# A change to a kernel

A Trainium2 kernel in raw Bass. Each change is traced through the code before it is run; then its result is given, and at the end why.

## The inputs

From the reference program:

~~~python
kernel_name = 'mk_sandwich_d1_jaxref_r8_4e29d8'
~~~

The reference program's inputs, by name, type and shape:

~~~text
L0_attn_x: float32 [16, 512, 128]
L0_attn_ln_w: float32 [4, 128]
L0_attn_ln_b: float32 [4, 128]
L0_attn_log_dt: float32 [4, 128]
L0_attn_A_re_log: float32 [4, 128, 32]
L0_attn_A_im: float32 [4, 128, 32]
L0_attn_C_re: float32 [4, 128, 32]
L0_attn_C_im: float32 [4, 128, 32]
L0_attn_D_skip: float32 [4, 128]
L0_attn_W_out: float32 [4, 256, 128]
L0_attn_b_out: float32 [4, 256]
L0_ffn_w1: float32 [8, 512, 128]
L0_ffn_w2: float32 [8, 128, 256]
L0_ffn_router_w: float32 [8, 128]
~~~

## The kernel

This version passes the check below. Parts that the changes do not touch are left out, as marked.

~~~python
import concourse.bass as bass
from concourse import mybir
from contextlib import ExitStack
P = 128
NL, H, N = 4, 128, 32
B, L = 16, 512
J = L // P
TILES = J * B
CHUNK = 16
CHUNKS = TILES // CHUNK
PART = 8
NORMS = TILES // PART
QUADS = TILES // 4
DVE_TILES = 1
FIRST_DVE_TILES = 2
NORMS_BEFORE = QUADS * (4 - FIRST_DVE_TILES) + (NL - 1) * QUADS * (4 - DVE_TILES)
PAIRS = [range(q, q + 2) for q in range(0, QUADS, 2)]
UNITS = [range(q, q + 2) for q in range(0, QUADS - 2, 2)] + [range(QUADS - 2, QUADS - 1), range(QUADS - 1, QUADS)]
E, I = 8, 256
CHOICES = ((0, 12), (12, 24), (36, 20), (56, 8))
LAST_QUADS = [(first + n) // 4 - 1 for first, n in CHOICES]
CHOICE_OF = [c for c, (_, n) in enumerate(CHOICES) for _ in range(n // 4)]
MOST_CHOICE = max(n for _, n in CHOICES)
DENSE = (3, 14, 15)
DENSE_CHOICES = [CHOICE_OF[q] for q in DENSE]
SEGMENTS = ((0, 12), (16, 20), (36, 20))
SEGS = len(SEGMENTS)
MOST = max(n for _, n in SEGMENTS)
XP = 2 * P
XTS = [(2 * P * tiles + E * (XP - 1)) // XP for _, tiles in SEGMENTS]
FIRSTS = [sum(XTS[:g]) for g in range(SEGS)]
EXPERT_TILES = sum(XTS)
MOST_X = max(XTS)
UNROLL = 4
RING = 4
DENSE_PAIRS = 2 * len(DENSE)
DENSE_STEPS = E * DENSE_PAIRS
H_AT = {q: q + 4 for q in range(QUADS)}
H_AT[14], H_AT[15] = 17, 18
COPY_LAG = 11
CHOOSE_AT, COUNT_AT, PLACE_AT = (14, 20, 25), (15, 21), (16, 22)
LAST_STEPS = QUADS + COPY_LAG
IN_QUADS = 27
AT_LOGITS = 3
NA, NB = 16, 32
GROUP = 4
GROUPS = H // GROUP
SLOTS = 12
TOEP_SLOTS = SLOTS + 3
WORK_SLOTS = 8
HALF_LOADED = (16, 18, 20, 22, 24, 26, 28, 30)
BAND = 32
Z2_BY_DVE = 2
GATHERED = [q for q in range(QUADS) if q not in DENSE]
WEIGHT_STEPS = (19, 20)
SUM_GROUP, TURN_GROUP, BIAS_LAG = 5, 9, 11
KPAD = 128
PARTS_OF_H = 4
H_WITH_COPIES = [range(0, 3), range(3, 4), range(4, 5), range(5, 6), range(6, 7), range(7, 8), range(8, 9), range(9, 10), range(10, 16)]
KROW = KPAD + L
EPS = 1e-5
F32 = mybir.dt.float32
F16 = mybir.dt.float16
BF16 = mybir.dt.bfloat16
I32 = mybir.dt.int32
U32 = mybir.dt.uint32
ALU = mybir.AluOpType
ACT = mybir.ActivationFunctionType
AX = mybir.AxisListType
TWO_PI = 6.283185307179586
TWO_PI_HI = 6.28125
TWO_PI_LO = TWO_PI - TWO_PI_HI
Z_SCALE = 1024.0
K_SCALE = 8192.0
W_SCALE = 256.0
ROUND = 12582912.0
ROOT_SEED = 1597463007.0
PI = 3.1415925
TURN = 6.283185
def toep_landed(layer, g):
    users = range(g % TOEP_SLOTS, GROUPS, TOEP_SLOTS)
    loads = [2 if user in HALF_LOADED else 1 for user in users]
    return (layer * sum(loads) + sum(loads[:g // TOEP_SLOTS + 1])) * 16
class Steps:
    def __init__(self, eng, sem, base=0):
        self.eng, self.sem, self.base, self.n = eng, sem, base, 0
    def done(self, ins):
        ins.then_inc(self.sem, 1)
        self.n += 1
    def after(self):
        self.eng.wait_ge(self.sem, self.base + self.n)
EARLY = 4
LATE = 4
BEFORE = 2 * E * len([q for q in DENSE if 4 * q < SEGMENTS[1][0]])
AFTER = BEFORE + EXPERT_TILES
STEPS = EXPERT_TILES + DENSE_STEPS
LOOPED = BEFORE + 8
TURNS = (AFTER - 6 - LOOPED) // UNROLL + 1
TURNS_WOVEN = 7
BURST = 3
GATHER_SEMS = 6
SUM_AT = {3: 60, 0: 62, 1: 66, 2: 72, 4: 80, 5: 86, 6: 90, 7: 96, 8: 102, 9: 108, 10: 114, 11: 118, 14: 122, 12: 124, 15: 126,
          13: 128}
PLACES_AT, GATE_AT, CHOICE_AT, LEADS_AT, EXP_AT, GATES_AT = (0, 2), 2, (16, 18), 20, 52, 56
NORM_GROUPS = ((0, 16), (16, 20), (36, 12), (56, 8), (48, 8))
MOMENTS_AT = (74, 104, 120, 126, 128)
ROOT_AT = (76, 106, 122, 128, 130)
SHIFT_AT = (78, 108, 124, 130, 132)
NORM_AT = {0: 80, 1: 82, 2: 84, 3: 86, 4: 110, 5: 112, 6: 114, 7: 116, 8: 118, 9: 126, 10: 128, 11: 130, 14: 132, 15: 132,
           12: 134, 13: 134}
NORM_ORDER = list(NORM_AT)
assert sorted(NORM_ORDER) == sorted(SUM_AT) == list(range(QUADS))
LAST_CYCLE = max(NORM_AT.values()) + 2
class Step:
    def __init__(self, at, turn=None):
        self.at, self.turn = at, turn
    def __add__(self, d):
        return Step(self.at + d, self.turn)
    def div(self, d, per_turn=UNROLL):
        there = self.at // d
        return there if self.turn is None else self.turn * (per_turn // d) + there
    @property
    def n(self):
        return self.div(1)
    @property
    def pair(self):
        return self.div(2)
    @property
    def is_sorted(self):
        return BEFORE <= self.at < AFTER
    @property
    def tile(self):
        return (self + -BEFORE).n
    @property
    def tile_pair(self):
        return (self + -BEFORE).pair
    @property
    def dense(self):
        return 0 <= self.at < STEPS and not self.is_sorted
    @property
    def dense_no(self):
        return self.at if self.at < BEFORE else self.at - EXPERT_TILES
    @property
    def dense_at(self):
        quad, rest = divmod(self.dense_no, 2 * E)
        return rest // 2, 2 * quad + rest % 2
    @property
    def is_step(self):
        return 0 <= self.at < STEPS
def two(s, is_one):
    return [s + d for d in range(2) if is_one(s + d)]
def cycles(eng, cycle, turns, last):
    for s in range(0, LOOPED, 2):
        cycle(Step(s))
    with eng.Fori(0, turns) as i:
        for s in range(LOOPED, LOOPED + UNROLL, 2):
            cycle(Step(s, i))
    for s in range(LOOPED + turns * UNROLL, last + 1, 2):
        cycle(Step(s))
def build(nc, x, a_re_log, a_im, c_re, c_im, log_dt, d_skip, ln_w, ln_b, w_out, b_rows, w1, w2, router, out):
    kd = nc.dram_tensor("kernels_dram", [NL, H, KROW, 2], F16)
    z_sorted = [nc.dram_tensor(f"z_sorted{g}", [(XTS[g] + XTS[g] % 2) * XP, H], F32) for g in range(SEGS)]
    y_sorted = [nc.dram_tensor(f"y_sorted{g}", [XTS[g] * XP, H], F32) for g in range(SEGS)]
    ctx = ExitStack()
    with ctx:
        def sb(name, shape):
            return ctx.enter_context(nc.sbuf_tensor(name, shape, F32))
        def sem(name):
            return ctx.enter_context(nc.semaphore(name))
        psum = ctx.enter_context(nc.psum_tensor("bank", [P, 8, 512], F32))
# ... lines 171 to 200 left out
        one = sb("one", [P, 1])
# ... lines 202 to 211 left out
        def gate_of(q):
            return psum[:, q % 2 * 2:q % 2 * 2 + 2, :].rearrange("p b (t n) -> p (b t) n", t=2)[:, :, H:2 * H]
        def value_of(q):
            return psum[:, q % 2 * 2:q % 2 * 2 + 2, :].rearrange("p b (t n) -> p (b t) n", t=2)[:, :, 0:H]
        def counts_bank(c):
            return bank[(6, 7, 0)[c]]
        def all_tiles(buf):
            return buf[:, :, :].rearrange("p c t -> p (c t)")
        def tiles_of(buf, quads):
            return buf[:, :, :].rearrange("p c t -> p (c t)")[:, quads[0] * 4:(quads[-1] + 1) * 4]
# ... lines 222 to 226 left out
        def big(buf, at, n):
            return buf[:, at:at + H * n].rearrange("p (h n) -> p h n", h=H)
# ... lines 229 to 256 left out
        at = [0]
        def part(n, *dims):
            piece = toep_flat[:, at[0]:at[0] + n]
            at[0] += n
            return piece
# ... lines 262 to 267 left out
        WE = 2 * I
# ... lines 269 to 289 left out
        at[0] = -(-at[0] // 4) * 4
# ... lines 291 to 301 left out
        def y_psum(s):
            return bank[6 + s.at // 2 % 2][:, s.at % 2 * 2 * H:(s.at % 2 + 1) * 2 * H]
        def y_of(k, t, n=1):
            if t // 4 in DENSE:
                at_d = DENSE.index(t // 4) * 4 + t % 4
                return dense_sum[:, at_d:at_d + n, :]
            c, at_c = divmod(t, CHUNK)
            buf, at_t = (z_tok, ybuf)[c // 2], c % 2 * 2 * CHUNK + k * CHUNK + at_c
            return buf[:, at_t:at_t + n, :]
# ... lines 311 to 318 left out
        s_yw, s_yfull = sem("y_weighted"), sem("y_biased")
# ... lines 320 to 334 left out
        s_var, s_rstd = sem("ln_var"), sem("ln_rstd")
        s_up, s_down = sem("upper_band_copied"), sem("lower_band_copied")
        s_toep = [sem(f"toep_loaded{s}") for s in range(TOEP_SLOTS)]
        s_z, s_conv, s_y = sem("z_ready"), sem("conv_done"), sem("y_ready")
        s_yT, s_gelu, s_w, s_glu_in = sem("yT_done"), sem("gelu_done"), sem("w_done"), sem("glu_in")
# ... lines 340 to 362 left out
        def toep_slot(g):
            s = g % TOEP_SLOTS
            if s < SLOTS:
                return toep16[:, s]
            return glu16[:, s - SLOTS] if s < SLOTS + 2 else toep_last[:, :, :].bitcast(F16).rearrange("p g (l k) -> p g l k", k=2)
        def toep_words(g):
            s = g % TOEP_SLOTS
            if s < SLOTS:
                return toep[:, s]
            if s < SLOTS + 2:
                return glu_work[:].rearrange("p a b n -> p (a b n)").rearrange("p (s g l) -> p s g l", s=2, g=GROUP)[:, s - SLOTS]
            return toep_last[:, :, :]
        def copy_up(g):
            t = toep_words(g)
            return t[0:BAND, :, 2 * BAND:L], t[BAND:2 * BAND, :, BAND:L - BAND]
        def copy_down(g):
            t = toep_words(g)
            return t[3 * BAND:P, :, 0:L - BAND], t[2 * BAND:3 * BAND, :, BAND:L]
        block = ctx.enter_context(nc.Block())
        @block.sync
        def _(sp):
# ... lines 384 to 405 left out
            def load_group(layer, g):
                s = g % TOEP_SLOTS
                if g == TOEP_SLOTS:
                    sp.wait_ge(s_z, (layer + 1) * QUADS)
                    sp.dma_start(k_row, bass.AP(kd, layer * (H * KROW * 2) + KPAD * 2, [[KROW * 2, P], [1, 2 * L]])
                                 .bitcast(F32)).then_inc(s_k_row, 16)
                    sp.dma_start(wo, bass.AP(w_out.tensor, layer * (2 * H), [[NL * 2 * H, P], [1, 2 * H]])).then_inc(s_wo_in, 16)
                    sp.dma_start(b_rest[0], bass.AP(b_rows.tensor, layer * (2 * H), [[0, 3], [1, 2 * H]])).then_inc(s_brow, 16)
                last_user = g - TOEP_SLOTS if g >= TOEP_SLOTS else max(range(s, GROUPS, TOEP_SLOTS)) - GROUPS
                if SLOTS <= g < SLOTS + 2 and not (isinstance(layer, int) and layer == 0):
                    sp.wait_ge(s_hadd, layer * QUADS)
                    if g == SLOTS:
                        sp.dma_start(w_cur[:, :], bass.AP(ln_w.tensor, layer * H, [[0, P], [1, H]])).then_inc(s_w_in, 16)
                elif g >= TOEP_SLOTS or not (isinstance(layer, int) and layer == 0):
                    sp.wait_ge(s_conv, layer * GROUPS + (GROUPS + last_user + 1))
                first = KPAD - (P - 1)
                at_g = layer * (H * KROW * 2) + (g * GROUP * KROW + first) * 2
                if g in HALF_LOADED:
                    for row, n, col in ((BAND, 2 * BAND, BAND), (3 * BAND, BAND, L - BAND)):
                        src = bass.AP(kd, at_g + (row + col) * 2, [[2, n], [KROW * 2, GROUP], [1, 2 * (L - col)]])
                        sp.dma_start(toep_slot(g)[row:row + n, :, col:L, :].rearrange("p g l k -> p g (l k)"),
                                     src).then_inc(s_toep[s], 16)
                else:
                    src = bass.AP(kd, at_g, [[2, P], [KROW * 2, GROUP], [1, 2 * L]])
                    sp.dma_start(toep_slot(g).rearrange("p g l k -> p g (l k)"), src).then_inc(s_toep[s], 16)
            def load_kernels(layer, groups=range(GROUPS)):
                for g in groups:
                    load_group(layer, g)
            KERNEL_GROUPS = H // 16
            early = {3: (0, 1, 2), 4: (3, 4), 5: (5, TOEP_SLOTS - 1)}
            for kg in range(KERNEL_GROUPS):
                sp.wait_ge(s_ksb, 2 + kg + 1)
# ... lines 438 to 450 left out
            for kg in range(2, KERNEL_GROUPS):
                sp.wait_ge(s_kd[kg], 16 * NL)
            load_kernels(0, [10, 11, *range(TOEP_SLOTS, GROUPS)])
            with sp.Fori(1, NL - 1) as layer:
                load_kernels(layer)
# ... lines 456 to 458 left out
            sp.dma_start(stage[0], w1[:, 0:E // 2, :]).then_inc(s_ew[0], 16)
            last_in_ybuf = max(g for g in range(GROUPS) if WORK_SLOTS <= g % TOEP_SLOTS < SLOTS)
            sp.wait_ge(s_conv, GROUPS + (NL - 1) * GROUPS + last_in_ybuf + 1)
            sp.dma_start(ybuf[:, :, :], x).then_inc(s_x2, 16)
# ... lines 463 to 465 left out
            def rows(buf, n):
                return buf[n * XP:(n + 1) * XP, :].rearrange("(p t) h -> p (t h)", t=2)
            def load(n):
                g = [n >= first for first in FIRSTS].count(True) - 1
                if n == FIRSTS[g]:
                    sp.wait_ge(s_scat[g], 16 * 2 * SEGMENTS[g][1])
                if n >= RING:
                    sp.wait_ge(s_xT, n - RING + 1)
                sp.dma_start(x_tile[:, n % RING].rearrange("p t h -> p (t h)"),
                             rows(z_sorted[g], n - FIRSTS[g])).then_inc(s_xt[n % RING], 16)
            def store(n):
                g = [n >= first for first in FIRSTS].count(True) - 1
                sp.wait_ge(s_yout, n // 2 + 1)
                sp.dma_start(rows(y_sorted[g], n - FIRSTS[g]), y_tile[:, n % RING, :]).then_inc(s_yt[n % RING], 16)
            sp.wait_ge(s_wlo, 2)
            LAG = 12
# ... lines 482 to 494 left out
        def _(pool):
# ... lines 496 to 501 left out
            nc.gpsimd.memset(half_pi[:, :], TWO_PI / 4).then_inc(s_iota, 1)
            nc.gpsimd.memset(cp_blk, 0.0).then_inc(s_blk0, 1)
            nc.gpsimd.memset(same_layer, 0.0).then_inc(s_same0, 1)
            pool.wait_ge(s_same0, 1)
            for layer in range(NL):
                rows = slice(layer * N, (layer + 1) * N)
                nc.gpsimd.memset(same_layer[rows, rows], 1.0).then_inc(s_same, 1)
            pool.wait_ge(s_same, NL)
            pool.wait_ge(s_sel, 3)
            nc.gpsimd.affine_select(out=ident[:, :], in_=ident[:, :], compare_op=ALU.not_equal, fill=1.0,
                                    base=0, pattern=[[-1, P]], channel_multiplier=1).then_inc(s_sel, 1)
            nc.gpsimd.affine_select(out=d_sel[:, :, 0:1], in_=d_sel[:, :, 0:1], compare_op=ALU.not_equal, fill=1.0,
                                    base=0, pattern=[[-N, NL], [0, 1]], channel_multiplier=1).then_inc(s_sel, 1)
            for c in range(CHUNKS):
                pool.wait_ge(s_var, 2 * c + 1)
                nc.gpsimd.tensor_tensor(rstd_of[:, c], var_z[:, c], neg_half[:, :], ALU.pow).then_inc(s_rstd, 1)
                pool.wait_ge(s_var, 2 * c + 2)
                nc.gpsimd.tensor_tensor(rstd_h[:, c], var_h[:, c], neg_half[:, :], ALU.pow).then_inc(s_rstd, 1)
            G = nc.gpsimd
            MOMENT_STEPS = 7 * len(UNITS)
            def moments_of(steps, quads, stats, sums, diff, m2, s_in):
                n = len(quads) * 4
                first = quads[0] % 4 * 4
                at = slice(first, first + n)
                mean_u, rstd_u, shift_u = (tiles_of(buf, quads) for buf in (mean_of, rstd_of, shift_of))
                steps.done(G.tensor_tensor(sums[:, at, :], stats[:, at, 1:3], stats[:, at, 4:6], ALU.add))
                steps.done(G.tensor_tensor(diff[:, at], stats[:, at, 1], stats[:, at, 4], ALU.subtract))
                steps.after()
                steps.done(G.tensor_tensor(diff[:, at], diff[:, at], diff[:, at], ALU.mult))
                steps.done(G.tensor_scalar(m2[:, at], sums[:, at, 1], 4.0 / H, 4.0 * EPS, ALU.mult, ALU.add))
                steps.done(G.tensor_scalar(mean_u, sums[:, at, 0], -0.5, None, ALU.mult))
                steps.after()
                steps.done(G.tensor_tensor(m2[:, at], m2[:, at], diff[:, at], ALU.add))
                steps.after()
                steps.done(G.tensor_tensor(rstd_u, m2[:, at], neg_half[:, 0:n], ALU.pow))
                steps.after()
                G.tensor_tensor(shift_u, mean_u, rstd_u, ALU.mult).then_inc(s_in, 1)
            def weigh(layer):
                pool.wait_ge(s_w_in, (layer + 1) * 16)
                for g in range(GROUPS - 2):
                    pool.wait_ge(s_y, 4 + layer * GROUPS + g + 1)
                    y = y_conv[:, :, g]
                    w = w_cur[:, g * GROUP:(g + 1) * GROUP].unsqueeze(1).unsqueeze(3).to_broadcast([P, QUADS, GROUP, 4])
                    G.tensor_tensor(y, y, w, ALU.mult).then_inc(s_yw, 1)
            with pool.Fori(0, NL - 1) as layer:
                weigh(layer)
                mp = Steps(pool, s_moment, layer * MOMENT_STEPS)
                for u, quads in enumerate(UNITS):
                    pool.wait_ge(s_bn, layer * TILES + (quads[-1] + 1) * 4)
                    moments_of(mp, quads, stats, sums, diff, m2, s_norm_in)
                assert mp.n == MOMENT_STEPS, mp.n
            weigh(NL - 1)
            pool.wait_ge(s_conv, GROUPS + NL * GROUPS)
            nc.gpsimd.iota(rank, pattern=[[-1, E]], base=E, channel_multiplier=0,
                           allow_small_or_imprecise_dtypes=True).then_inc(s_mc, 1)
            nc.gpsimd.iota(tile_no, pattern=[[1, MOST_X]], base=0, channel_multiplier=0,
                           allow_small_or_imprecise_dtypes=True).then_inc(s_mc, 1)
            nc.gpsimd.memset(ones8, 1.0).then_inc(s_mc, 1)
            nc.gpsimd.memset(all_ones, 1.0).then_inc(s_mc, 1)
            nc.gpsimd.memset(dense_sum, 0.0).then_inc(s_mc, 1)
            pool.wait_ge(s_mc, 5)
            nc.gpsimd.affine_select(out=below, in_=all_ones, compare_op=ALU.is_gt, fill=0.0,
                                    base=0, pattern=[[1, P]], channel_multiplier=-1).then_inc(s_mc, 1)
            last_layer = Steps(pool, s_moment, (NL - 1) * MOMENT_STEPS)
            def h_moments(u):
                pool.wait_ge(s_bn, (NL - 1) * TILES + (PAIRS[u][-1] + 1) * 4)
                moments_of(last_layer, PAIRS[u], stats, sums, diff, m2, s_norm_in)
            def z2_moments(u):
                pool.wait_ge(s_bn2, (PAIRS[u][-1] + 1) * 4)
                moments_of(last_layer, PAIRS[u], z2_stats, z2_sums, z2_diff, z2_m2, s_z2_in)
            transfers, burst, left = [0], [0], [0]
            def in_burst(most):
                if left[0] == 0:
                    burst[0] += 1
                    pool.wait_ge(s_hid, min(2 * burst[0], most))
                    left[0] = BURST
                left[0] -= 1
            def scatter(g, from_dma=0, to_dma=None):
                first, n = SEGMENTS[g]
                pool.wait_ge(s_slots, g + 1)
                if g == 0 and from_dma == 0:
                    pool.wait_ge(s_fill, 16 * SEGS)
                for i in range(from_dma, 2 * n if to_dma is None else to_dma):
                    k, t = i // n, first + i % n
                    if transfers[0] >= IN_QUADS + AT_LOGITS:
                        in_burst((BEFORE + FIRSTS[g] - 6) // 2 * 2 + 2)
                    elif transfers[0] == IN_QUADS:
                        pool.wait_ge(s_logits, len(CHOICES))
                    elif transfers[0] < IN_QUADS and transfers[0] % 3 == 0:
                        pool.wait_ge(s_z2T, QUADS - IN_QUADS // 3 + 1 + transfers[0] // 3)
                    transfers[0] += 1
                    nc.gpsimd.indirect_dma_start(
                        out=z_sorted[g][:, :], out_offset=bass.IndirectOffsetOnAxis(ap=slot[:, k, t:t + 1], axis=0),
                        in_=ybuf[:, t, :], in_offset=None).then_inc(s_scat[g], 16)
            def gather(q):
                g = [4 * q >= start for start, _ in SEGMENTS].count(True) - 1
                if 4 * q == SEGMENTS[g][0]:
                    for m in range(RING):
                        pool.wait_ge(s_yt[m], 16 * len(range(m, FIRSTS[g] + XTS[g], RING)))
                    burst[0] = max(burst[0], (BEFORE + FIRSTS[g] + XTS[g]) // 2 + 3)
                done, again = s_gath[GATHERED.index(q) % GATHER_SEMS], GATHERED.index(q) // GATHER_SEMS
                if again:
                    pool.wait_ge(done, again * 16 * 8)
                for k in range(2):
                    for t in range(4 * q, 4 * q + 4):
# ... lines 607 to 620 left out
            for q in GATHERED:
                if 4 * q == SEGMENTS[-1][0]:
                    for g, (_, n) in enumerate(SEGMENTS):
                        pool.wait_ge(s_scat[g], 16 * 2 * n)
                gather(q)
        @block.scalar
        def _(act):
            A = nc.scalar.activation
# ... lines 629 to 656 left out
            def block(g):
                act.wait_ge(s_kps, g + 1)
                for layer in range(NL):
                    rows = slice(layer * N, (layer + 1) * N)
                    for k, src in ((0, cp_re), (1, cp_im)):
                        A(cp_blk[rows, g % 2, k, :, layer, :], src[rows, g * 16:(g + 1) * 16, :],
                          ACT.Copy).then_inc(s_blk, 1)
            act.wait_ge(s_blk0, 1)
            for g in range(H // 16):
# ... lines 666 to 669 left out
            act.wait_ge(s_pwT, 1)
            A(unscale[:, :], bank[3][:, 0:P:N], ACT.Copy).then_inc(s_unscale, 1)
            act.wait_ge(s_unscale, 1)
            def normalize(q, base, unit, by_dve):
                act.wait_ge(s_norm_in, unit)
                if q >= len(norm_bufs):
                    act.wait_ge(s_z, base * QUADS + q - len(norm_bufs) + 1)
                rstd_q, shift_q = tiles_of(rstd_of, [q]), tiles_of(shift_of, [q])
                for k in range(4 - by_dve):
                    A(norm_bufs[q % len(norm_bufs)][:, :, k], hres[:, q * 4 + k, :], ACT.Identity,
                      scale=rstd_q[:, k:k + 1], bias=shift_q[:, k:k + 1]).then_inc(s_norm, 1)
            def high_part(q, base, norms, norms_dve, scale=2.0 * Z_SCALE):
                act.wait_ge(s_norm, norms)
                act.wait_ge(s_norm_dve, norms_dve)
                A(z_conv[:, q, :, :, 0], norm_bufs[q % len(norm_bufs)], ACT.Copy, scale=scale).then_inc(s_z1, 1)
            act.wait_ge(s_kz, 16)
            act.wait_ge(s_fill, 16 * SEGS)
            FIRST = 4 - FIRST_DVE_TILES
            for q in range(QUADS + 1):
                if q < QUADS:
                    normalize(q, 0, q // 4 + 1, FIRST_DVE_TILES)
                if q > 0:
                    high_part(q - 1, 0, q * FIRST, q * FIRST_DVE_TILES, 1.0)
            def in_place(quads):
                for q in quads:
                    act.wait_ge(s_h_in, q // 4 + 1)
                    act.wait_ge(s_norm, (q + 1) * FIRST)
                    act.wait_ge(s_norm_dve, (q + 1) * FIRST_DVE_TILES)
                    rstd_q, shift_q = tiles_of(rstd_h, [q]), tiles_of(shift_h, [q])
                    for k in range(4):
                        tile = hres[:, q * 4 + k, :]
                        A(tile, tile, ACT.Identity, scale=rstd_q[:, k:k + 1], bias=shift_q[:, k:k + 1]).then_inc(s_h, 1)
            def in_conv(layer):
                A(b_cur[:, :], lnb[:, bass.ds(layer, 1)], ACT.Copy, scale=Z_SCALE).then_inc(s_cur, 1)
                A(unscale_cur[:, :], unscale[:, bass.ds(layer, 1)], ACT.Copy).then_inc(s_cur, 1)
                first_layer = isinstance(layer, int) and layer == 0
                if first_layer:
                    in_place(H_WITH_COPIES[0])
                for i, g in enumerate(HALF_LOADED):
                    act.wait_ge(s_toep[g % TOEP_SLOTS], toep_landed(layer, g))
                    A(*copy_up(g), ACT.Copy).then_inc(s_up, 1)
                    A(*copy_down(g), ACT.Copy).then_inc(s_down, 1)
                    if i == 0:
                        act.wait_ge(s_yb_ps, layer + 1)
                        A(y_bias.rearrange("p j h t -> p (j h) t"), bank[4].unsqueeze(2).to_broadcast([P, J * H, 4]),
                          ACT.Copy).then_inc(s_yb, 1)
                        act.wait_ge(s_wo_in, (layer + 1) * 16)
                        for half, scale in ((0, 0.5), (1, 1.0)):
                            cols = slice(half * H, (half + 1) * H)
                            A(wo_cur[:, cols], wo[:, cols], ACT.Copy, scale=scale).then_inc(s_wo, 1)
                    if first_layer:
                        in_place(H_WITH_COPIES[i + 1])
                act.wait_ge(s_cur, (layer + 1) * 2)
            def glu_parts(layer):
                def gelu(q):
                    act.wait_ge(s_yT, layer * QUADS + q + 1)
                    ap = bank[6 + q % 2]
                    back = bass.AP(ap.tensor, ap.offset + P - 1, [list(ap.ap[0]), [P, 4], [-1, P]])
                    A(g_act[:, q % 2, :, :], back, ACT.Gelu_apprx_tanh, scale=unscale_cur[:, 0:1]).then_inc(s_gelu, 1)
                def tanh(q):
                    act.wait_ge(s_w, layer * QUADS + q + 1)
                    act.wait_ge(s_glu, layer * QUADS + q + 1)
                    A(g_tanh[:, q % 2], gate_of(q), ACT.Tanh, scale=0.5).then_inc(s_glu_in, 1)
                return gelu, tanh
            in_conv(0)
            with act.Fori(0, NL - 1) as layer:
                gelu, tanh = glu_parts(layer)
                BY_ACT = 4 - DVE_TILES
                def normalize_q(q):
                    unit = [q in quads for quads in UNITS].index(True)
                    normalize(q, layer + 1, CHUNKS + layer * len(UNITS) + unit + 1, DVE_TILES)
                def high_q(q):
                    high_part(q, layer + 1, QUADS * FIRST + layer * (QUADS * BY_ACT) + (q + 1) * BY_ACT,
                              QUADS * FIRST_DVE_TILES + layer * (QUADS * DVE_TILES) + (q + 1) * DVE_TILES)
                for q in range(QUADS):
                    gelu(q)
                    if q > 0:
                        tanh(q - 1)
                    if q >= 6:
                        high_q(q - 6)
                    if q >= 5:
# ... lines 751 to 758 left out
            def high_weights(i):
                act.wait_ge(s_ew[i], 16)
                if i == 0:
                    act.wait_ge(s_conv, GROUPS + NL * GROUPS)
                A(pair_of[i][:, 0], stage[i], ACT.Copy, scale=W_SCALE).then_inc(s_whi, 1)
            def normalize_h(q):
                act.wait_ge(s_norm_in, CHUNKS + (NL - 1) * len(UNITS) + q // 2 + 1)
                if q >= len(unit_bufs):
                    act.wait_ge(s_x1, q - len(unit_bufs) + 1)
                rstd_q, shift_q = tiles_of(rstd_of, [q]), tiles_of(shift_of, [q])
                for k in range(4):
                    A(unit_bufs[q % len(unit_bufs)][:, k, :], hres[:, q * 4 + k, :], ACT.Identity,
                      scale=rstd_q[:, k:k + 1], bias=shift_q[:, k:k + 1]).then_inc(s_norm, 1)
            def normalize_z2(q):
                if q < Z2_BY_DVE * 4:
                    act.wait_ge(s_z2_in, q // 2 + 1)
                else:
                    act.wait_ge(s_z2_dve, q // 4 - Z2_BY_DVE + 1)
                rstd_q, shift_q = tiles_of(rstd_of, [q]), tiles_of(shift_of, [q])
                for k in range(4):
                    A(ybuf[:, q * 4 + k, :], hres[:, q * 4 + k, :], ACT.Identity,
                      scale=rstd_q[:, k:k + 1], bias=shift_q[:, k:k + 1]).then_inc(s_z2, 1)
            def z2T_copy(q):
                act.wait_ge(s_z2T, q + 1)
                if q in DENSE:
                    pairs = slice(2 * DENSE.index(q), 2 * DENSE.index(q) + 2)
                    A(xT_dense[:, pairs, 0:XP], bank[4].rearrange("p (s n) -> p s n", s=2), ACT.Copy, scale=2.0 * Z_SCALE).then_inc(s_dhi, 1)
                if q - 2 in DENSE:
                    act.wait_ge(s_dlow, DENSE.index(q - 2) + 1)
                A(z2T[:, q % 2, :], bank[4], ACT.Copy).then_inc(s_z2sb, 1)
            for q in range(LAST_STEPS):
                if q < QUADS:
# ... lines 791 to 804 left out
            def exponentials():
                act.wait_ge(s_dlead, len(DENSE))
                A(dense_lead[:, 4:], dense_lead[:, 4:], ACT.Exp, scale=2.0).then_inc(s_dexp, 1)
                act.wait_ge(s_lead, 2)
                A(logits, logits, ACT.Exp, scale=2.0).then_inc(s_lexp, 1)
                A(top[:, 1, :], top[:, 1, :], ACT.Exp, scale=2.0).then_inc(s_lexp, 1)
            def silu(s):
                act.wait_ge(s_hid, s.n + 1)
                A(gate_act[:, s.at % 2, :], bank[2 + s.at % 2 * 2][:, :], ACT.Silu,
                  scale=1.0 / (Z_SCALE * W_SCALE)).then_inc(s_silu, 1)
            def xT_high(tiles):
                first, n = tiles[0], len(tiles)
                m = first.at % RING
                if first.at >= BEFORE + RING:
                    act.wait_ge(s_hid, (first + (n - RING)).n)
                act.wait_ge(s_xT, (first + n).tile)
                A(xT[:, m:m + n, 0:XP], bank[m // 2].rearrange("p (s n) -> p s n", s=2)[:, 0:n], ACT.Copy,
                  scale=2.0 * Z_SCALE).then_inc(s_xThi, 1)
            def y_out(tiles):
                first, n = tiles[0], len(tiles)
                m = first.at % RING
                if first.at >= BEFORE + RING:
                    for j in range(n):
                        act.wait_ge(s_yt[m + j], (first + -BEFORE).div(RING) * 16)
                A(y_tile[:, m:m + n, :], bank[6 + m // 2].rearrange("p (s n) -> p s n", s=2)[:, 0:n], ACT.Copy,
                  scale=1.0 / (Z_SCALE * W_SCALE)).then_inc(s_yout, 1)
            def cycle(s):
                steps = two(s, lambda t: t.is_step)
                for t in steps:
                    silu(t)
                ahead = two(s + EARLY, lambda t: t.is_sorted)
                if ahead:
                    xT_high(ahead)
                done = two(s + -LATE, lambda t: t.is_sorted)
                if done:
                    act.wait_ge(s_yps, (s + (2 - LATE)).n)
                    y_out(done)
                woven(s)
            def root(i):
                first, n = NORM_GROUPS[i]
                act.wait_ge(s_var, 2 * CHUNKS + i + 1)
                A(all_tiles(rstd_of)[:, first:first + n], y_var[:, first:first + n], ACT.Sqrt).then_inc(s_root, 1)
            def last_normalize(q):
                i = [first <= 4 * q < first + n for first, n in NORM_GROUPS].index(True)
                act.wait_ge(s_last_in, i + 1)
                for t in range(4 * q, 4 * q + 4):
                    y1 = y_of(0, t)[:, 0, :]
                    A(y1, y1, ACT.Identity, scale=all_tiles(rstd_of)[:, t:t + 1],
                      bias=all_tiles(shift_of)[:, t:t + 1]).then_inc(s_last, 1)
            def woven(s):
                if s.at == EXP_AT:
                    exponentials()
                for q in NORM_ORDER:
                    if s.turn is None and NORM_AT[q] == s.at:
                        last_normalize(q)
                for i in range(len(NORM_GROUPS)):
                    if s.turn is None and ROOT_AT[i] == s.at:
                        root(i)
            cycles(act, cycle, TURNS_WOVEN, LAST_CYCLE)
        @block.tensor
        def _(pe):
            MM = nc.tensor.matmul
# ... lines 867 to 891 left out
            def convolve(layer):
                pe.wait_ge(s_z, (layer + 1) * QUADS)
                for g in range(GROUPS):
                    if g in HALF_LOADED:
                        copied = layer * len(HALF_LOADED) + HALF_LOADED.index(g) + 1
                        pe.wait_ge(s_up, copied)
                        pe.wait_ge(s_down, copied)
                    else:
                        pe.wait_ge(s_toep[g % TOEP_SLOTS], toep_landed(layer, g))
                    pe.wait_ge(s_y, layer * GROUPS + g + 1)
                    for c in range(GROUP):
# ... lines 903 to 918 left out
                def forward(q):
                    if q >= 2:
                        pe.wait_ge(s_gelu, layer * QUADS + q - 1)
                    for t in range(4):
                        last = nc.tensor.transpose(bank[6 + q % 2][:, t * P:(t + 1) * P],
                                                   y_flat[:, q, :, t], ident[:, :])
                    last.then_inc(s_yT, 1)
                def weights(q):
                    pe.wait_ge(s_glu, layer * QUADS + q + 1)
                    b = bu_cur[:, :].unsqueeze(1).to_broadcast([3, 2, 2 * H])
                    for half in range(2):
                        MM(bank[q % 2 * 2 + half], ones, b, start=True, stop=False)
                    pe.wait_ge(s_gelu, layer * QUADS + q + 1)
                    for t in range(4):
                        at = t % 2 * 2 * H
                        last = MM(bank[q % 2 * 2 + t // 2][:, at:at + 2 * H], g_act[:, q % 2, t, :], wo_cur[:, :],
                                  start=False, stop=(t % 2 == 1))
                    last.then_inc(s_w, 1)
# ... lines 937 to 947 left out
            def z2_transpose(q):
                pe.wait_ge(s_z2, (q + 1) * 4)
                if q >= 1:
                    pe.wait_ge(s_z2sb, q)
                for t in range(4):
                    last = nc.tensor.transpose(bank[4][:, t * P:(t + 1) * P], ybuf[:, q * 4 + t, :], ident[:, :])
                last.then_inc(s_z2T, 1)
            def route(q):
                c = CHOICE_OF[q]
                pe.wait_ge(s_z2sb, q + 1)
                if q * 4 == CHOICES[c][0] and c > 0:
                    pe.wait_ge(s_lread, c)
                for t in range(4):
                    at_t = (q * 4 + t - CHOICES[c][0]) * E
                    last = MM(bank[5][:, at_t:at_t + E], z2T[:, q % 2, t * P:(t + 1) * P], router_sb[:, :],
                              start=True, stop=True)
                if q in LAST_QUADS:
                    last.then_inc(s_logits, 1)
# ... lines 966 to 996 left out
            PARTS = ((0, 0), (0, 1), (1, 0))
            def transpose_in(s):
                m = s.at % RING
                pe.wait_ge(s_xt[m], ((s + -BEFORE).div(RING) + 1) * 16)
                for t in range(2):
                    at_t = (m % 2 * 2 + t) * P
                    last = nc.tensor.transpose(bank[m // 2][:, at_t:at_t + P], x_tile[:, m, t, :], ident[:, :])
                last.then_inc(s_xT, 1)
            experts = {}
            def owners(s, behind, ahead):
                _, values = nc.values_load_multi_w_load_instructions(
                    owner_of[0:1, bass.ds((s + -behind).tile, behind + ahead)], engines=(mybir.EngineType.PE,), min_val=0,
                    max_val=(E - 1) * WE, skip_runtime_bounds_check_because="the owner is the minimum with E - 1, times WE")
                for j in range(behind + ahead):
                    experts[s.at - behind + j] = values[j]
            def expert_of(s):
                return experts[s.at] if s.is_sorted else s.dense_at[0] * WE
            def weights_at(s, at, n):
                e = expert_of(s)
                return slice(e + at, e + at + n) if s.dense else bass.ds(e + at, n)
            def first_product(s):
                xT_s = xT[:, s.at % RING] if s.is_sorted else xT_dense[:, s.dense_at[1]]
                if s.at >= 2:
                    pe.wait_ge(s_inner, (s + -1).n)
                for piece in range(2 * I // P):
                    out = bank[2 + s.at % 2 * 2 + piece // 2]
                    for i, (pw, px) in enumerate(PARTS):
                        last = MM(out[:, piece % 2 * XP:(piece % 2 + 1) * XP],
                                  w1_row[:, pw, weights_at(s, piece * P, P)],
                                  xT_s[:, px * XP:(px + 1) * XP], start=(i == 0), stop=(i == 2))
                last.then_inc(s_hid, 1)
# ... lines 1028 to 1064 left out
        def _(dve):
            V = nc.vector
            TT, STT, TS = V.tensor_tensor, V.scalar_tensor_tensor, V.tensor_scalar
# ... lines 1068 to 1070 left out
            def turn_off(out, ang, cnt):
                st.done(TS(cnt, ang, 1.0 / TWO_PI, ROUND, ALU.mult, ALU.add))
                st.after()
                st.done(TS(cnt, cnt, ROUND, None, ALU.subtract))
                st.after()
                st.done(STT(out, cnt, -TWO_PI_HI, ang, ALU.mult, ALU.add))
                st.after()
                st.done(STT(out, cnt, -TWO_PI_LO, out, ALU.mult, ALU.add))
                st.after()
            def part_of_turn(ang, cnt, unit, n):
                st.done(TT(ang, over(unit, n), iota[:, 0:n].unsqueeze(1).to_broadcast([P, H, n]), ALU.mult))
                st.after()
                st.done(TS(cnt, ang, ROUND, None, ALU.add))
                st.after()
                return STT(ang, cnt, ROUND, ang, ALU.subtract, ALU.subtract)
            def over(v, n):
                return v.unsqueeze(2).to_broadcast([P, H, n])
# ... lines 1088 to 1104 left out
            def first_shifts(c):
                dve.wait_ge(s_rstd, 2 * c + 1)
                STT(shift_of[:, c], mean_of[:, c], -1.0, rstd_of[:, c], ALU.mult, ALU.mult).then_inc(s_norm_in, 1)
                dve.wait_ge(s_rstd, 2 * c + 2)
                STT(shift_h[:, c], mean_of[:, c], -1.0, rstd_h[:, c], ALU.mult, ALU.mult).then_inc(s_h_in, 1)
# ... lines 1110 to 1165 left out
            def magnitude(out, a):
                return TS(out.bitcast(U32), a.bitcast(U32), 0x7FFFFFFF, None, ALU.bitwise_and)
            def power(out, a):
                return TS(out.bitcast(U32), a.bitcast(U32), 0x7F800000, None, ALU.bitwise_and)
# ... lines 1170 to 1211 left out
            def normalize(q, by_dve, z_done):
                if z_done is not None:
                    dve.wait_ge(s_z, z_done)
                rstd_q, shift_q = tiles_of(rstd_of, [q]), tiles_of(shift_of, [q])
                for k in range(4 - by_dve, 4):
                    TS(norm_bufs[q % len(norm_bufs)][:, :, k], hres[:, q * 4 + k, :], rstd_q[:, k:k + 1],
                       shift_q[:, k:k + 1], ALU.mult, ALU.add).then_inc(s_norm_dve, 1)
            def low_part(q, i, scale=2.0 * Z_SCALE):
                dve.wait_ge(s_z1, i + 1)
                hi, lo = (z_conv[:, q, :, :, k] for k in range(2))
                STT(lo, norm_bufs[q % len(norm_bufs)], scale, hi, ALU.mult, ALU.subtract).then_inc(s_z, 1)
            def row(buf, t):
                return buf[:, bass.ds(t, 1), :].rearrange("p a h -> p (a h)")
            def evacuate(g):
                dve.wait_ge(s_kps, 2 + g + 1)
                k_ps = bank[g % 2][0:NL * NA, :].rearrange("p (c b) -> p c b", b=NB)
                part = [k_sb[:, g * 16:(g + 1) * 16, :, k] for k in (1, 0)]
                V.tensor_copy(part[0], k_ps).then_inc(s_k1, 1)
                dve.wait_ge(s_k1, g + 1)
                TT(part[1], k_ps, part[0], ALU.subtract).then_inc(s_ksb, 1)
# ... lines 1232 to 1264 left out
            LAYER_STEPS = 12
            dve.sem_inc(s_y, 4)
            def in_conv(layer):
                sp = Steps(dve, s_lay_dve, layer * LAYER_STEPS)
                def reduce(g):
                    dve.wait_ge(s_conv, GROUPS + layer * GROUPS + g + 1)
                    V.tensor_reduce(y_conv[:, :, g].rearrange("p q c t -> p c q t"),
                                    bank[g % 4][:, :].rearrange("p (c q t k) -> p c q t k", c=GROUP, t=4, k=2),
                                    AX.X, ALU.add).then_inc(s_y, 1)
                def bias(g):
                    if g >= GROUPS - 2:
                        dve.wait_ge(s_w_in, (layer + 1) * 16)
                        dve.wait_ge(s_y, 4 + layer * GROUPS + g + 1)
                        sp.done(TT(y_conv[:, :, g], y_conv[:, :, g],
                                   w_cur[:, g * GROUP:(g + 1) * GROUP].unsqueeze(1).unsqueeze(3).to_broadcast([P, QUADS, GROUP, 4]),
                                   ALU.mult))
                        sp.after()
                    else:
                        dve.wait_ge(s_yw, layer * (GROUPS - 2) + g + 1)
                    y = y_conv[:, :, g].rearrange("p (j b) c t -> p j b (c t)", j=J)
                    b = (y_bias[:, :, g * GROUP:(g + 1) * GROUP].rearrange("p j c t -> p j (c t)").unsqueeze(2)
                         .to_broadcast([P, J, B // 4, GROUP * 4]))
                    TT(y, y, b, ALU.add).then_inc(s_yfull, 1)
                def kernel_sum():
                    dve.wait_ge(s_k_row, (layer + 1) * 16)
                    sp.done(TT(k_sum, k_pair[:, :, 0], k_pair[:, :, 1], ALU.add))
                    sp.after()
                    sp.done(V.tensor_tensor_scan(k_sum, one[:, :].to_broadcast([P, L]), k_sum, 0.0, ALU.mult, ALU.add))
                    dve.wait_ge(s_cur, (layer + 1) * 2)
                    sp.after()
                    TS(k_sum, k_sum, b_cur[:, 0:1], None, ALU.mult).then_inc(s_k_sum, 1)
                def bias_rows():
                    dve.wait_ge(s_brow, (layer + 1) * 16)
                    sp.done(TS(b_rest[0][:, 0:H], b_rest[0][:, 0:H], 0.5, None, ALU.mult))
                    sp.after()
                    for k in range(3):
                        sp.done(V.tensor_copy(b_piece[:, k], b_rest[k]))
                        sp.after()
                        if k < 2:
                            sp.done(TT(b_rest[k + 1], b_rest[k], b_piece[:, k], ALU.subtract))
                            sp.after()
                    sp.done(TS(b_rest[1], b_piece[:, 0], ident[0:3, 0:1], None, ALU.mult))
                    sp.after()
                    sp.done(STT(b_rest[2], b_piece[:, 1], ident[0:3, 1:2], b_rest[1], ALU.mult, ALU.add))
                    sp.after()
                    STT(bu_cur[:, :], b_piece[:, 2], ident[0:3, 2:3], b_rest[2], ALU.mult, ALU.add).then_inc(s_bu, 1)
                LAG, biased = BIAS_LAG, 0
                for g in range(GROUPS):
                    reduce(g)
                    if g == SUM_GROUP:
                        kernel_sum()
                    if g == LAG:
                        dve.wait_ge(s_yb, layer + 1)
                    if g == 2 * LAG:
                        bias_rows()
                    upto = max(biased, g - LAG + 1 if g <= 2 * LAG else min(g - 1, biased + 2))
                    for done_g in range(biased, upto):
                        bias(done_g)
                    biased = upto
                for g in range(biased, GROUPS):
                    bias(g)
                assert sp.n == LAYER_STEPS, sp.n
            def unit_of(q):
                return [q in quads for quads in UNITS].index(True)
            def glu_parts(layer):
                def glu(q):
                    dve.wait_ge(s_glu_in, layer * QUADS + q + 1)
                    STT(g_out[:, q % 2], g_tanh[:, q % 2], 1.0, value_of(q), ALU.add, ALU.mult).then_inc(s_glu, 1)
                def residual(q):
                    dve.wait_ge(s_glu, 2 + layer * QUADS + q + 1)
                    h4 = hres[:, q * 4:(q + 1) * 4, :]
                    TT(h4, g_out[:, q % 2], h4, ALU.add).then_inc(s_hadd, 1)
                    dve.wait_ge(s_hadd, layer * QUADS + q + 1)
                    if q >= 4:
                        dve.wait_ge(s_norm_in, CHUNKS + layer * len(UNITS) + unit_of(q - 4) + 1)
                    for k in range(4):
                        V.bn_stats(stats[:, q % 4 * 4 + k, :], hres[:, q * 4 + k, :]).then_inc(s_bn, 1)
                return glu, residual
            with dve.Fori(0, NL - 1) as layer:
                in_conv(layer)
                dve.wait_ge(s_h, TILES)
                glu, residual = glu_parts(layer)
                def normalize_q(q):
                    dve.wait_ge(s_norm_in, CHUNKS + layer * len(UNITS) + unit_of(q) + 1)
                    normalize(q, DVE_TILES, (layer + 1) * QUADS + q - len(norm_bufs) + 1)
                def low_q(q):
                    low_part(q, (layer + 1) * QUADS + q)
                for q in range(QUADS):
                    if q >= 1:
                        glu(q - 1)
# ... lines 1355 to 1370 left out
            def add_x(q):
                tiles = slice(q * 4, (q + 1) * 4)
                if q == 0:
                    dve.wait_ge(s_x2, 16)
                dve.wait_ge(s_norm, NORMS_BEFORE + (q + 1) * 4)
                STT(hres[:, tiles, :], unit_bufs[q % len(unit_bufs)], 2.0, ybuf[:, tiles, :], ALU.mult, ALU.add).then_inc(s_x1, 1)
                dve.wait_ge(s_x1, q + 1)
                if 4 <= q < Z2_BY_DVE * 4 + 4:
                    dve.wait_ge(s_z2_in, (q - 4) // 2 + 1)
                for k in range(4):
                    V.bn_stats(z2_stats[:, q % 4 * 4 + k, :], hres[:, q * 4 + k, :]).then_inc(s_bn2, 1)
# ... lines 1382 to 1406 left out
            def low_weights(i):
                dve.wait_ge(s_whi, i + 1)
                STT(pair_of[i][:, 1], stage[i], W_SCALE, pair_of[i][:, 0], ALU.mult, ALU.subtract).then_inc(s_wlo, 1)
            def read_logits(c):
                first, n = CHOICES[c]
                dve.wait_ge(s_logits, c + 1)
                V.tensor_copy(logits[:, first:first + n, :],
                              bank[5][:, 0:n * E].rearrange("p (t e) -> p t e", e=E)).then_inc(s_lread, 1)
# ... lines 1415 to 1417 left out
                def wide(v):
                    return v.to_broadcast([P, n, E])
# ... lines 1420 to 1440 left out
            def mark(c):
                first, n = CHOICES[c]
                TT(mask[:, 0:n], hot_of[:, 0, 0:n], hot_of[:, 1, 0:n], ALU.add).then_inc(s_mask, 1)
                for d, q in enumerate(DENSE):
                    if DENSE_CHOICES[d] == c:
                        quad, quad_d = slice(4 * q, 4 * q + 4), slice(4 * d, 4 * d + 4)
                        TT(dense_lead[:, quad_d], logits[:, quad, :],
                           top[:, 0, quad].unsqueeze(2).to_broadcast([P, 4, E]), ALU.subtract).then_inc(s_dlead, 1)
                        dve.wait_ge(s_mask, c + 1)
                        st.done(V.tensor_copy(dense_gate[:, quad_d], mask[:, 4 * q - first:4 * q - first + 4]))
            def choose(c):
                read_logits(c)
                best_of(c, 0)
                best_of(c, 1)
                mark(c)
            def dense_low(d):
                dve.wait_ge(s_z2sb, DENSE[d] + 1)
                STT(xT_dense[:, 2 * d:2 * d + 2, XP:2 * XP], z2T[:, DENSE[d] % 2, :].rearrange("p (s n) -> p s n", s=2),
                    2.0 * Z_SCALE, xT_dense[:, 2 * d:2 * d + 2, 0:XP], ALU.mult, ALU.subtract).then_inc(s_dlow, 1)
            def gates(tiles, exps):
                dve.wait_ge(s_dexp, exps)
                st.after()
                st.done(STT(dense_gate[:, tiles], dense_gate[:, tiles], 1.0 / (Z_SCALE * W_SCALE), dense_lead[:, tiles],
                            ALU.mult, ALU.mult))
                st.after()
            def leads():
                dve.wait_ge(s_dlead, len(DENSE))
                TT(logits, logits, top[:, 0, :].unsqueeze(2).to_broadcast([P, TILES, E]), ALU.subtract).then_inc(s_lead, 1)
                TT(top[:, 1, :], top[:, 1, :], top[:, 0, :], ALU.subtract).then_inc(s_lead, 1)
            def token_sums():
                dve.wait_ge(s_lexp, 2)
                st.done(V.tensor_reduce(total.unsqueeze(2), logits, AX.X, ALU.add))
                st.after()
                st.done(STT(eps_of, total, EPS, total, ALU.mult, ALU.mult))
# ... lines 1475 to 1508 left out
            def places(g):
                bases(g)
                slots(g)
# ... lines 1512 to 1529 left out
            def gated(s):
                dve.wait_ge(s_silu, s.n + 1)
                if s.at >= 4:
                    dve.wait_ge(s_yps, (s + -3).n)
                TT(inner[:, s.at % 4, :], bank[3 + s.at % 2 * 2][:, :], gate_act[:, s.at % 2, :], ALU.mult).then_inc(s_inner, 1)
            def xT_low(tiles):
                first, n = tiles[0], len(tiles)
                m = first.at % RING
                dve.wait_ge(s_xThi, first.tile_pair + 1)
                STT(xT[:, m:m + n, XP:2 * XP], bank[m // 2].rearrange("p (s n) -> p s n", s=2)[:, 0:n], 2.0 * Z_SCALE,
                    xT[:, m:m + n, 0:XP], ALU.mult, ALU.subtract).then_inc(s_xTsb, 1)
            def accumulate(s):
                (e, pair), d = s.dense_at, s.dense_no
                dve.wait_ge(s_yps, min(s.pair * 2 + 2, STEPS))
                if BEFORE <= s.pair * 2 < AFTER:
                    dve.wait_ge(s_yout, s.tile_pair + 1)
                if e > 0:
                    dve.wait_ge(s_acc, d - 1)
                for t in range(2):
                    tile = dense_sum[:, 2 * pair + t, :]
                    last = STT(tile, y_psum(s)[:, t * H:(t + 1) * H], dense_gate[:, 2 * pair + t, e:e + 1], tile, ALU.mult, ALU.add)
                last.then_inc(s_acc, 1)
            def cycle(s):
                steps = two(s, lambda t: t.is_step)
                for t in steps:
                    gated(t)
                ahead = two(s + EARLY, lambda t: t.is_sorted)
                if ahead:
                    xT_low(ahead)
                for t in two(s + -LATE, lambda t: t.dense):
                    accumulate(t)
                woven(s)
            def sum_quad(q):
                if q in DENSE:
                    dve.wait_ge(s_acc, (DENSE.index(q) + 1) * 2 * E)
                else:
                    done, times = s_gath[GATHERED.index(q) % GATHER_SEMS], GATHERED.index(q) // GATHER_SEMS + 1
                    dve.wait_ge(done, times * 16 * 8)
                    for t in range(4 * q, 4 * q + 4):
                        y1, y2 = (y_of(k, t)[:, 0, :] for k in range(2))
                        st.done(STT(y1, y2, top[:, 1, t:t + 1], y1, ALU.mult, ALU.add))
                    st.after()
                for t in range(4 * q, 4 * q + 4):
                    st.done(V.bn_stats(y_stats[:, t, :], y_of(0, t)[:, 0, :]))
# ... lines 1574 to 1587 left out
            def last_shift(i):
                first, n = NORM_GROUPS[i]
                rstd_i, mean_i, shift_i = (all_tiles(buf)[:, first:first + n] for buf in (rstd_of, mean_of, shift_of))
                dve.wait_ge(s_root, i + 1)
                st.done(V.reciprocal(rstd_i, rstd_i))
                st.after()
                STT(shift_i, mean_i, -1.0, rstd_i, ALU.mult, ALU.mult).then_inc(s_last_in, 1)
            def result(q):
                tiles = slice(4 * q, 4 * q + 4)
                dve.wait_ge(s_last, 4 * (NORM_ORDER.index(q) + 1))
                TT(hres[:, tiles, :], y_of(0, 4 * q, 4), hres[:, tiles, :], ALU.add).then_inc(s_res, 1)
# ... lines 1599 to 1628 left out
_NAMES = ("x", "a_re_log", "a_im", "c_re", "c_im", "log_dt", "d_skip", "ln_w", "ln_b", "w_out", "b_rows",
          "w1", "w2", "router")
def kernel(**inputs):
# ... lines 1632 to 1644 left out
    for name, a in zip(_NAMES, laid):
        a = np.ascontiguousarray(a)
        arrays[f"in_{name}"] = a
        args.append(nc.dram_tensor(f"in_{name}", a.shape, mybir.dt.from_np(a.dtype), kind="ExternalInput").ap())
    args.append(nc.dram_tensor("out_0", (P, TILES, H), F32, kind="ExternalOutput").ap())
# ... lines 1650 to 1654 left out
~~~

## The check

Each version is built for the chip and then run in the instruction-level simulator with its race detector on. The run must end, and the outputs must be finite and agree with the reference within bounds. A version can fail by a data race, a semaphore race, a deadlock, NaN or inf, wrong values, a read of memory that it has not written, or a refusal by the build. The simulator fills memory that was never written with NaN and refuses most reads of bytes that still belong to an earlier tile. The race detector takes semaphore waits and drains, with what follows from them, as order. Queue order serves between TensorE's matmuls and transposes, except in the row-tile case below; on another engine it does not order a compute instruction's write after an earlier compute instruction's read, whatever the distance. It also counts as data races, when nothing orders them, two engines on one PSUM bank and 32-partition quadrant, reads included; two matmuls from different row tiles of one tiling mode into one bank and quadrant; and two Pool instructions in which different Q7 cores both read or both write the same 16 partitions, the cores being counted from each operand's start partition. A wait on an engine's compute instruction covers its earlier compute instructions. Most reads of SBUF or PSUM bytes last written under another tensor's name are refused, padding included.

## Change 1, to the kernel above

~~~diff
--- before.py
+++ after.py
@@ -48,15 +48,16 @@
 SLOTS = 12
 TOEP_SLOTS = SLOTS + 3
 WORK_SLOTS = 8
-HALF_LOADED = (16, 18, 20, 22, 24, 26, 28, 30)
+HALF_LOADED = (17, 19, 22, 24, 27, 29)
 BAND = 32
+COPY_AHEAD = 7
 Z2_BY_DVE = 2
 GATHERED = [q for q in range(QUADS) if q not in DENSE]
 WEIGHT_STEPS = (19, 20)
 SUM_GROUP, TURN_GROUP, BIAS_LAG = 5, 9, 11
 KPAD = 128
 PARTS_OF_H = 4
-H_WITH_COPIES = [range(0, 3), range(3, 4), range(4, 5), range(5, 6), range(6, 7), range(7, 8), range(8, 9), range(9, 10), range(10, 16)]
+H_WITH_COPIES = [range(0, 5), range(5, 7), range(7, 9), range(9, 11), range(11, 14), range(14, 16), range(16, 16)]
 KROW = KPAD + L
 EPS = 1e-5
 F32 = mybir.dt.float32
@@ -539,6 +540,11 @@
             def weigh(layer):
                 pool.wait_ge(s_w_in, (layer + 1) * 16)
                 for g in range(GROUPS - 2):
+                    if g + COPY_AHEAD in HALF_LOADED:
+                        ahead = g + COPY_AHEAD
+                        pool.wait_ge(s_toep[ahead % TOEP_SLOTS], toep_landed(layer, ahead))
+                        up_to, up_from = copy_up(ahead)
+                        G.tensor_copy(up_to, up_from).then_inc(s_up, 1)
                     pool.wait_ge(s_y, 4 + layer * GROUPS + g + 1)
                     y = y_conv[:, :, g]
                     w = w_cur[:, g * GROUP:(g + 1) * GROUP].unsqueeze(1).unsqueeze(3).to_broadcast([P, QUADS, GROUP, 4])
@@ -707,7 +713,6 @@
                     in_place(H_WITH_COPIES[0])
                 for i, g in enumerate(HALF_LOADED):
                     act.wait_ge(s_toep[g % TOEP_SLOTS], toep_landed(layer, g))
-                    A(*copy_up(g), ACT.Copy).then_inc(s_up, 1)
                     A(*copy_down(g), ACT.Copy).then_inc(s_down, 1)
                     if i == 0:
                         act.wait_ge(s_yb_ps, layer + 1)
~~~

### Trace

1. Hunks.
- `HALF_LOADED` becomes (17, 19, 22, 24, 27, 29): touches `load_group`, `toep_landed`, `s_toep`, `s_up`, `s_down`, `convolve`.
- `COPY_AHEAD = 7` is new.
- `H_WITH_COPIES` has seven ranges: `in_place`, `s_h`, `hres`.
- `weigh` on Pool gains a wait on `s_toep` and `G.tensor_copy(up_to, up_from).then_inc(s_up, 1)`.
- ACT `in_conv` loses the `copy_up` activation; its `s_toep` wait stays, and no wait is removed.

2. Slots, with `TOEP_SLOTS` = 15: 17→2, 19→4, 22→7, 24→9, 27→12, 29→14. Slot 2 has users 2 and 17, loads [1, 2], so `toep_landed(0, 17)` = 48, layer 1 gives 96, layer 3 gives 192. `load_group` issues two DMAs of 16 for a half-loaded group, which agrees. Slot 12 is `glu_work` in `toep_words` and `glu16` in `toep_slot`; their definitions are left out.

3. `H_WITH_COPIES`: index 0 and `i + 1` up to 6 need seven entries, and seven exist. The ranges cover quads 0 to 15 once; `range(16, 16)` is empty. `s_h` reaches 64 = `TILES`.

4. `s_up` counts: Pool copies at g = 10, 12, 15, 17, 20, 22, all within `range(GROUPS - 2)`, in `HALF_LOADED` order. PE waits for `layer * 6 + index + 1`. Only Pool increments `s_up` now, six per layer over four layers. The counts match.

5. Can the new Pool wait close a cycle? At g = 10, layer 0, Pool waits for group 17's load. That load waits on `s_conv` ≥ `GROUPS + last_user + 1` = 32 + 2 + 1, convolution of group 2. In general the load of g + 7 needs convolution g − 8. PE at group 17 needs the copy, which follows the Pool multiply of group 9, needing `s_y` ≥ 14, DVE's `reduce(9)`. Last case: PE group 29 needs multiply 21, so `reduce(21)`; before that DVE has biased up to group 9 (`g - LAG + 1` at g = 20), needing `s_yw` 10. All of these lie earlier. The entry wait `s_w_in` is issued at group 12 after `s_hadd` of the previous layer. No cycle forms.

6. Slot reuse. The Pool copy writes rows 0:32 after the load landed, which followed convolution of the earlier user. The next load into the slot waits on `s_conv` of this group, which followed `s_up`. For slot 12 in the next layer the wait is `s_hadd`, which follows the whole convolution through the DVE chain. ACT's `copy_down` reads rows 64:96 and writes 96:128, columns 0:480, disjoint from Pool's write and from the second DMA's columns 480:512.

7. Operand legality: the copy is SBUF to SBUF, fp32 words, no PSUM. Source `t[BAND:2 * BAND, :, BAND:L - BAND]` and destination `t[0:BAND, :, 2 * BAND:L]` are both [32, 4, 448]. The source starts at partition 32, the destination at 0. The Trainium skill, GPSIMD Engine Reference, states that each core owns 16 partitions for ordinary compute, and does not say that differing start partitions are refused. The source rows 32:64, columns 32:480, are written by the first DMA.

8. Neighbours on Pool. The copy is issued between the multiply of group g − 1 and the multiply of group g, `G.tensor_tensor(y, y, w, ALU.mult)` over all 128 partitions. Counting cores from each operand's start partition, the copy reads partitions 32–47 with core 0 and 48–63 with core 1. The multiply reads partitions 32–47 with core 2 and 48–63 with core 3. Different cores read the same 16 partitions, which the check counts as a race between unordered Pool instructions. The copy's writes, partitions 0–31 by cores 0 and 1, match the multiply's cores.

9. Does a wait order the pair? After the copy at g = 10 stands only `pool.wait_ge(s_y, 4 + 10 + 1)`, met by `reduce(10)`, which follows convolution 10. Nothing there depends on `s_up`, first awaited by PE at group 17. Before the copy stands only the `s_toep` wait, tracing to convolution 2; DVE first waits on `s_yw` at g = 11, so multiply 9 is not covered either. The GPSIMD Engine Reference warns that consecutive Pool instructions form no barrier between cores. One doubt remains: the two reads are of different tensors, and the rule is worded by partitions rather than by bytes.

10. Pool queue order in `moments_of` and later code is unchanged; the final copy of a layer is covered there through `s_bn`.

11. Weighing. Counts, slot reuse and cycles close. The possible alternative is a build refusal for the shifted partitions, for which no rule is stated. The unordered pair of step 9 arises on every schedule at layer 0, g = 10, with core 0 of the copy and core 2 of the multiply both on partitions 32–47. A data race is the expected first failure.

Verdict before the run: it fails with a data race (chance of passing: 33 in 100).

### Result

The version failed with a data race.

~~~text
RaceCondition: Serialization hazard (Pool instruction with Q7 core 2 reading SBUF partitions 32-47 then Pool instruction with Q7 core 0 reading SBUF partitions 32-47): the earlier instruction is Pool instruction #37 and engine Pool is only synchronized with Pool instructions through #27 when the current instruction issues; two Q7 cores both reading, or both writing, the same 16 SBUF partitions at the same time can corrupt data and hang the Pool engine (seen on trn2 hardware). Make the Pool engine wait for the earlier instruction's completion before it issues the current one.
Earlier instruction:
I-1009 :  PL TensorTensor wait:S[y_ready]>=R[Pool_tmp_1006] out=[dt.float32@zbuf_set+144:[[8192, 128], [512, 16], [1, 16]]] in=[dt.float32@zbuf_set+144:[[8192, 128], [512, 16], [1, 16]], dt.float32@w_cur_set+36:[[128, 128], [0, 16], [1, 4], [0, 4]]] op=AluOpType.mult  update:S[y_weighted]++1
Current instruction:
I-1017 :  PL TensorCopy wait:S[toep_loaded2]>=R[Pool_tmp_1014] out=[dt.float32@toep_set+4160:[[24576, 32], [512, 4], [1, 448]]] in=[dt.float32@toep_set+790560:[[24576, 32], [512, 4], [1, 448]]]  update:S[upper_band_copied]++1
~~~

## Trying a fix

Step 9 found this: #37, the `y_weighted` multiply, reads partitions 32-47 with core 2, and the `upper_band_copied` `TensorCopy` with core 0, while Pool is synchronized only through #27. Waits on `s_yw` before and `s_up` after each copy order both neighbours.

~~~diff
--- before.py
+++ after.py
@@ -544,6 +544,8 @@
                         ahead = g + COPY_AHEAD
                         pool.wait_ge(s_toep[ahead % TOEP_SLOTS], toep_landed(layer, ahead))
+                        pool.wait_ge(s_yw, layer * (GROUPS - 2) + g)
                         up_to, up_from = copy_up(ahead)
                         G.tensor_copy(up_to, up_from).then_inc(s_up, 1)
+                        pool.wait_ge(s_up, layer * len(HALF_LOADED) + HALF_LOADED.index(ahead) + 1)
                     pool.wait_ge(s_y, 4 + layer * GROUPS + g + 1)
                     y = y_conv[:, :, g]
~~~

Before the copy at g, exactly `layer * 30 + g` multiplies have been issued, so the `s_yw` wait covers the last one. The `s_up` wait counts six copies per layer and covers this copy before the next multiply. Both await earlier Pool work, so no cycle arises. The remaining risks are left-out uses of these semaphores and a hidden fault in the changed loads or band copies; the printed slot reuse and zero padding appear sound. Chance of passing: 88 in 100.

The patched version passed the check.

The run confirms that the waits on `s_yw` and `s_up` cure the reported pair and keep the upper-band copy on Pool; the patched version was not run on a chip. The `s_yw` wait answers the message. The `s_up` wait orders the multiply after the copy, a pair that no run reported or tested alone. The patch gives up the overlap of each copy with the multiplies on either side of it.

## Why change 1 failed

The deciding rule comes from the check and the message: two unordered Pool instructions race when different Q7 cores both read the same 16 partitions, with cores counted from each operand's start partition. The tensors may differ, because the rule goes by partition.

Before the change the copy ran on ACT, and the Pool multiplies all start at partition 0, so each core kept its own partitions.

The message says that such a pair can corrupt data and hang Pool on trn2; no version was run on a chip.

The trace in hindsight. The forecast was right. Steps 8 and 9 decided it and hold: step 8 put the cores of copy and multiply on the same partitions, and step 9 found no wait on either side that orders the pair. The message names the earlier neighbour, which step 9 listed as "not covered either".

The result settles both doubts: reads of different tensors do count, and the build accepted the shifted partitions of step 7. The pair with the multiply after the copy was never reported; the patched version orders both pairs. What step 5 says of `s_w_in` holds only from layer 1 on: in layer 0 the printed `load_group` does not issue that load at group 12, and the code that does is left out; the result does not turn on it. Steps 5 and 6 leaned on the partly left-out `convolve`, and step 2 on left-out slot definitions; the pass of the patched version fits their conclusions.

To carry over. When Pool instructions have operands that start at different partitions, map cores to 16-partition groups from each operand's start partition, for every pair of them that no wait orders, neighbours or not. Where different cores both read or both write the same group, even of different tensors, the later instruction must come after a wait or an explicit drain that covers the earlier one's completion.
